# A change to a kernel

A Trainium2 kernel in raw Bass. Each change is traced through the code before it is run; then its result is given, and at the end why.

## The inputs

From the reference program:

~~~python
kernel_name = 'mk_decoder_preln_d1_seqx_r4_41ae4d'
~~~

The reference program's inputs, by name, type and shape:

~~~text
x: float32 [8, 512, 256]
ctx_1024: float32 [8, 64, 256]
mask_SxS2_ik1: int32 [512, 64]
L0_attn_w_q: float32 [16, 64, 256]
L0_attn_w_k: float32 [16, 64, 256]
L0_attn_w_v: float32 [16, 64, 256]
L0_attn_w_o: float32 [1024, 256]
L0_xattn_Wq: float32 [256, 256]
L0_xattn_bq: float32 [256]
L0_xattn_Wk: float32 [256, 256]
L0_xattn_bk: float32 [256]
L0_xattn_Wv: float32 [256, 256]
L0_xattn_bv: float32 [256]
L0_ffn_w1_w: float32 [1024, 256]
L0_ffn_w1_s: float32 [1024]
L0_ffn_w2_w: float32 [1024, 256]
L0_ffn_w2_s: float32 [1024]
L0_ffn_h1_w: float32 [1024, 1024]
L0_ffn_h1_s: float32 [1024]
L0_ffn_h2_w: float32 [1024, 1024]
L0_ffn_h2_s: float32 [1024]
L0_ffn_w3_w: float32 [256, 1024]
L0_ffn_w3_s: float32 [256]
~~~

## The kernel

This version passes the check below. Parts that the changes do not touch are left out, as marked.

~~~python
import concourse.bass as bass
from concourse import mybir
from contextlib import ExitStack
B, T, C, H = 8, 512, 256, 16
NT = 4
NEG = -1e30
EPS = 1e-5
NG, NP = B * H, B * H // 2
class Waits:
    def __init__(self, e):
        self.e, self.at = e, {}
    def wait_ge(self, sem, n):
# ... lines 13 to 36 stand in the diff
    o += [("consts",), ("ln", 0, 0), ("xload", 1), ("xk", 0), ("xk", 1), ("xt", 0, 0), ("xq", 0)]
    o += [("xv", w) for w in range(4)]
    j = 5
    for n, kind in ((0, "xs"), (2, "xe"), (2, "xpt"), (1, "xo"), (0, "ln"), (1, "xt"), (6, None)):
        for _ in range(n):
            o.append(("piece", j))
            j += 1
            if j == 9:
                o.append(("flag", 2))
        if kind in ("ln", "xt"):
            o.append((kind, 0, 1))
# ... lines 48 to 50 left out
    beside = {("w", 7): (("xt", 0),), ("h", 0): (("xq",),), ("h", 1): (("xs",), ("xe",)), ("h", 3): (("xpt",),),
# ... lines 52 to 95 left out
def program(nc, A, out):
    RMAX = bass.bass_isa.ReduceOp.max
    f32, f32r, i32 = mybir.dt.float32, mybir.dt.float32r, mybir.dt.int32
    ACT, ALU, AX = mybir.ActivationFunctionType, mybir.AluOpType, mybir.AxisListType
    root = ExitStack()
    x1_d = nc.dram_tensor("x1_scratch", (B, T, C), f32, kind="Internal").ap()
    x2_d = nc.dram_tensor("x2_scratch", (B, T, C), f32, kind="Internal").ap()
    h_d = nc.dram_tensor("h_scratch", (B, 8, 128, T), f32, kind="Internal").ap()
    x_in = A["x"].rearrange("b (t p) c -> b p t c", p=128)
    x1_v = x1_d.rearrange("b (t p) c -> b p t c", p=128)
    x2_v = x2_d.rearrange("b (t p) c -> b p t c", p=128)
    out_v = out.rearrange("b (t p) c -> b p t c", p=128)
    def sem(name):
        return root.enter_context(nc.semaphore(name))
    def sbf(cx, name, shape, dt=f32):
# ... lines 111 to 138 stand in the diff
    s1c = sbf(root, "s1c", [128, 4, 8])
    s3b = sbf(root, "s3b", [128, 256])
    hw = sbf(root, "hw", [128, 2, 8, 1024], f32r)
    rmax = [sbf(root, f"rmax{i}", [128, 16]) for i in range(2)]
    flag = [sbf(root, f"flag{i}", [128, 2]) for i in range(3)]
    XWq = sbf(root, "XWq", [128, 2, 2, 256], f32r)
    kT = sbf(root, "kT", [128, 2, 2, 512], f32r)
    vT = sbf(root, "vT", [128, 4, 2, 256], f32r)
    bqk = sbf(root, "bqk", [128, 2, 2])
    m01 = sbf(root, "m01", [128, 256])
    mneg = sbf(root, "mneg", [128, 256])
    xs = [sbf(root, f"xs{i}", [128, NT, 256]) for i in range(2)]
# ... lines 151 to 154 left out
    sf = sbf(root, "sf0", [128, 4, 64])
    pf = [sbf(root, f"pf{i}", [128, 4, 128]) for i in range(2)]
    pT = sbf(root, "pT0", [128, 2, 512], f32r)
    sm = sbf(root, "sm0", [128, NT, 9])
    st = sbf(root, "st0", [128, 12])
    gt = [sbf(root, f"gt{i}", [128, 512]) for i in range(2)]
    go = sbf(root, "go", [128, 1024])
    stg = sbf(root, "stg", [128, 1024])
    cx = ExitStack()
    XWk = sbf(cx, "XWk", [128, 2, 2, 256], f32r)
    XWv = sbf(cx, "XWv", [128, 2, 2, 256], f32r)
    ctr = sbf(cx, "ctr", [128, 2, 2, 512], f32r)
# ... lines 167 to 181 stand in the diff
    s_T, s_pthi, s_ptlo = sem("s_T"), sem("s_pthi"), sem("s_ptlo")
    s_av, s_ytmp, s_y = sem("s_av"), sem("s_ytmp"), sem("s_y")
    s_yhi, s_ylo = sem("s_yhi"), sem("s_ylo")
    s_o, s_xacc = sem("s_o"), sem("s_xacc")
    flat = lambda w, i: w[:, i, :, :].rearrange("p k f -> p (k f)")
    own = (slice(0, 64), slice(64, 128))
    OFF = {0: 0, 1: 512, 3: 896, 2: 1024}
# ... lines 189 to 203 stand in the diff
        kind = item[0]
        if kind == "xt":
            return s_xlo, 2 * item[1] + item[2] + 1
        if kind in "kq":
# ... lines 208 to 217 stand in the diff
            e.matmul(dst, whi, xlo, start=False, stop=False)
            return e.matmul(dst, wlo, xhi, start=False, stop=last)
        def beside(item):
            kind, bank = item[0], psum[Gbank[item]]
            if item in before:
                w.wait_ge(*side_done(before[item]))
            if kind == "xt":
                _, b, j = item
                w.wait_ge(s_const, 2)
                w.wait_ge(s_ln, 4 * b + 4)
                for t in range(NT):
                    m = e.transpose(bank[:, t * 128:t * 128 + 128], xn[:, t, j * 128:j * 128 + 128], ident[:, :])
                m.then_inc(s_xnT, 1)
            elif kind in "kq":
                P = item[1]
                b, fs = P // 8, slice(P % 8 * 128, P % 8 * 128 + 128)
                W, X = (Wk if kind == "k" else Wq), XTb[b % 2]
                w.wait_ge(s_alo, K_W if kind == "k" else Q_W)
                w.wait_ge(s_xlo, xT_done(b))
                for c in range(2):
                    m = mm3(bank[:, :], W[:, 0, c, fs], W[:, 1, c, fs], X[:, 0, c, :], X[:, 1, c, :], c == 0, c == 1)
                m.then_inc(s_qk, 1)
            elif kind == "v":
                _, Hf, t = item
                b, hh = divmod(Hf, 2)
                X, ts, fs = XTb[b % 2], slice(t * 128, t * 128 + 128), slice(hh * 512, hh * 512 + 512)
                w.wait_ge(s_alo, V_W)
                w.wait_ge(s_xlo, xT_done(b))
                for c in range(2):
# ... lines 247 to 252 stand in the diff
                w.wait_ge(s_ylo, 2 * Qr + 2)
                for t in (2 * tt, 2 * tt + 1):
                    o, ts = bank[:, t % 2 * 256:t % 2 * 256 + 256], slice(t * 128, t * 128 + 128)
                    for i in range(2):
                        P = 2 * Qr + i
# ... lines 258 to 332 stand in the diff
                _, b, j = item
# ... lines 334 to 347 stand in the diff
                w.wait_ge(s_av, 8 * (Hf - 1))
# ... lines 349 to 378 stand in the diff
        beside(("xt", 0, 1))
        beside(("k", 0))
        piece(2)
        piece(3)
        beside(("q", 0))
        piece(4)
        piece(5)
# ... lines 386 to 413 stand in the diff
        def piece(j):
# ... lines 415 to 428 stand in the diff
            w.wait_ge(s_ln, 4 * b + 1)
            for t in range(NT):
                m = e.bn_aggr(small[:, t, 6:8], small[:, t, 0:6])
            m.then_inc(s_ln, 1)
            w.wait_ge(s_ln, 4 * b + 2)
            e.tensor_scalar(small[:, :, 8:9], small[:, :, 7:8], EPS, None, ALU.add).then_inc(s_ln, 1)
        def ln_norm(b, t0):
# ... lines 436 to 442 stand in the diff
        def beside(item):
            kind, bank = item[0], psum[Gbank[item]]
            if kind == "xt":
                _, b, j = item
                w.wait_ge(s_xhi, 2 * b + j + 1)
# ... lines 448 to 495 stand in the diff
        ln_norm(0, 0)
        ln_norm(0, 2)
        piece(0)
        piece(1)
        beside(("xt", 0, 0))
        beside(("xt", 0, 1))
        beside(("k", 0))
        piece(2)
        piece(3)
        beside(("q", 0))
        piece(4)
        piece(5)
# ... lines 508 to 563 stand in the diff
            if P >= 4:
                w.wait_ge(s_o, 2 * ((P - 4) // 2) + 2)
# ... lines 566 to 577 stand in the diff
                        pattern=[[-1, 128]], channel_multiplier=1).then_inc(s_const, 1)
# ... lines 579 to 615 stand in the diff
    O2 = later_order()
    nth = {}
    for item in O2:
        nth[item] = len([i for i in nth if i[0] == item[0]])
    s_ld2 = [sem(f"s_ld2_{k}") for k in range(6)]
    s_hi2, s_lo2v, s_lo2p = sem("s_hi2"), sem("s_lo2v"), sem("s_lo2p")
    s_cld = [sem(f"s_cld{k}") for k in range(5)]
    s_m01, s_pz = sem("s_m01"), sem("s_pz")
    s_xs = [sem("s_xs0"), sem("s_xs1")]
    s_ln2, s_rstd2 = sem("s_ln2"), sem("s_rstd2")
# ... lines 626 to 679 left out
    for item in O2:
        if item[0] == "w":
            F += [("g", *item[1:]), ("u", *item[1:])]
        elif item[0] in ("h", "gh", "gout"):
            F.append(item)
        elif item[0] in ("xk", "xv", "xs", "xpt"):
            Xi.append(item)
        elif item[0] in ("xt", "xq", "xo"):
# ... lines 688 to 723 left out
    def pe_rest(e, w):
# ... lines 725 to 744 left out
        for item in O2:
# ... lines 746 to 839 left out
            elif kind == "gout":
                b, tt = a
# ... lines 842 to 856 left out
    def act_rest(e, w):
        def copy(dst, src):
            return e.activation(dst, src, ACT.Copy)
        for item in O2:
            kind, *a = item
            if kind == "piece":
                src, hi, lo, tile, k, _ = pieces[a[0]]
                w.wait_ge(s_ld2[k], ld_at[a[0]])
                copy(hi, tile).then_inc(s_hi2, 1)
            elif kind == "xk":
                w.wait_ge(s_xkf, a[0] + 1)
                copy(kT[:, 0, a[0], :], qf[a[0]][:, :]).then_inc(s_xkhi, 1)
            elif kind == "xv":
                w.wait_ge(s_xvf, a[0] + 1)
                copy(vT[:, a[0], 0, :], qf[a[0] % 2][:, 0:256]).then_inc(s_xvhi, 1)
            elif kind == "xt":
                b, which = a
                for j in range(2):
# ... lines 875 to 879 left out
                    copy(XTs[:, 0, j, :], bank2[(*item, j)][:, :]).then_inc(s_x2hi, 1)
            elif kind == "xq":
                b = a[0]
                for m in range(2):
                    w.wait_ge(s_xqf, 2 * b + m + 1)
                    w.wait_ge(s_xS, b)
                    copy(qT[:, 0, m, :], qf[m][:, :]).then_inc(s_xqhi, 1)
            elif kind == "xe":
# ... lines 888 to 892 left out
                for t in range(4):
                    i = e.activation(pf[b % 2][:, t, o:o + 64], sf[:, t, :], ACT.Exp, bias=st[:, t:t + 1], scale=1.0,
                                     accum_out=st[:, 4 + t:5 + t])
                i.then_inc(s_xe, 1)
            elif kind == "xpt":
# ... lines 898 to 900 left out
                copy(pT[:, 0, :], bank2[item][:, :]).then_inc(s_xphi, 1)
            elif kind == "w":
# ... lines 903 to 910 left out
                e.activation(gt[n % 2][:, :], bank2["g", b, m][:, :], ACT.Silu,
                             scale=s1c[:, 0, m:m + 1]).then_inc(s_silu, 1)
                if m not in POOL_HI:
# ... lines 914 to 920 left out
                    copy(Hb[:, 0, m, :], gt[n % 2][:, :]).then_inc(s_hhi[1], 1)
            elif kind == "h":
# ... lines 923 to 929 left out
                e.activation(go_[n % 2], bank2[item][:, :], ACT.Gelu, scale=s1c[:, 2, m:m + 1]).then_inc(s_gelu, 1)
            elif kind == "w3":
                w.wait_ge(s_wl3[a[0]], 16)
                w.wait_ge(s_xS, B)
                w.wait_ge(s_xo, 2 * B)
                copy(w3f[0][:, a[0] * 1024:a[0] * 1024 + 1024], stage3[a[0]]).then_inc(s_w3hi, 1)
            elif kind == "wsplit":
                m = a[0]
                w.wait_ge(s_wl3[m % 2], 16 * (m // 2 + 2))
                w.wait_ge(s_hid, 8 * (B - 1) + m + 1)
                copy(hw[:, 0, m, :], stage3[m % 2]).then_inc(s_w3hi, 1)
            elif kind == "gh":
# ... lines 942 to 945 left out
                if n < 2:
                    w.wait_ge(s_hlo, 8 * B)
                e.activation(gt[n % 2][:, :], bank2[item][:, :], ACT.Gelu,
                             scale=s1c[:, 3, m:m + 1]).then_inc(s_gelu2, 1)
# ... lines 950 to 952 left out
                else:
                    w.wait_ge(s_hid, 8 * B)
                copy(Hb[:, 0, m, :], gt[n % 2][:, :]).then_inc(s_ghi, 1)
    def dve_rest(e, w):
        def minus(dst, x, y):
            return e.tensor_tensor(dst, x, y.bitcast(f32), ALU.subtract)
# ... lines 959 to 964 left out
        for item in O2:
            kind, *a = item
            if kind == "piece":
                src, hi, lo, tile, k, on = pieces[a[0]]
                if on == "v":
                    w.wait_ge(s_hi2, a[0] + 1)
                    minus(lo, tile, hi).then_inc(s_lo2v, 1)
# ... lines 972 to 974 left out
            elif kind == "consts":
# ... lines 976 to 978 left out
                e.tensor_scalar(mneg[:, :], m01[:, :], 1.0, 1e9, ALU.subtract, ALU.mult).then_inc(s_m01, 1)
            elif kind == "ln":
                b, which = a
                at, x = ln_at(b, which), xs[0 if which or not b else 1]
# ... lines 983 to 991 left out
                w.wait_ge(s_ln2, at + 1)
# ... lines 993 to 995 left out
                w.wait_ge(s_ln2, at + 2)
                e.tensor_scalar(sm[:, :, 8:9], sm[:, :, 7:8], EPS, None, ALU.add).then_inc(s_ln2, 1)
# ... lines 998 to 1002 left out
            elif kind == "xk":
# ... lines 1004 to 1009 left out
                e.tensor_scalar(qf[m][:, :], bank2[item][:, :], bqk[:, 1, m:m + 1], None, ALU.add).then_inc(s_xkf, 1)
                w.wait_ge(s_xkhi, m + 1)
                minus(kT[:, 1, m, :], qf[m][:, :], kT[:, 0, m, :]).then_inc(s_xklo, 1)
            elif kind == "xv":
# ... lines 1014 to 1018 left out
                e.tensor_tensor(qf[i % 2][:, 0:256], bank2[item][:, 0:256], bvb, ALU.add).then_inc(s_xvf, 1)
                w.wait_ge(s_xvhi, i + 1)
                minus(vT[:, i, 1, :], qf[i % 2][:, 0:256], vT[:, i, 0, :]).then_inc(s_xvlo, 1)
            elif kind == "xt":
                b, which = a
                for j in range(2):
                    w.wait_ge(s_x2hi, xt_at(b, which) - 1 + j)
                    minus(XTs[:, 1, j, :], bank2[(*item, j)][:, :], XTs[:, 0, j, :]).then_inc(s_x2lo, 1)
            elif kind == "xq":
                b = a[0]
                for m in range(2):
# ... lines 1030 to 1035 left out
                    e.tensor_scalar(qf[m][:, :], bank2[(*item, m)][:, :], bqk[:, 0, m:m + 1], None,
                                    ALU.add).then_inc(s_xqf, 1)
            elif kind == "xs":
# ... lines 1039 to 1043 left out
                e.tensor_tensor(s4, bank2[item][:, 0:256], m01[:, :], ALU.mult).then_inc(s_xmask, 1)
                w.wait_ge(s_xmask, 3 * b + 1)
                e.tensor_tensor(s4, s4, mneg[:, :], ALU.add).then_inc(s_xmask, 1)
                w.wait_ge(s_xmask, 3 * b + 2)
                w.wait_ge(s_xn, 4 * b)
                e.tensor_reduce(st[:, 0:4], sf[:, :, :], AX.X, ALU.max, negate=True).then_inc(s_xmask, 1)
            elif kind == "xe":
                w.wait_ge(s_xe, a[0] + 1)
                e.reciprocal(st[:, 8:12], st[:, 4:8]).then_inc(s_xr, 1)
            elif kind == "xpt":
                w.wait_ge(s_xphi, a[0] + 1)
                minus(pT[:, 1, :], bank2[item][:, :], pT[:, 0, :]).then_inc(s_xplo, 1)
            elif kind == "xo":
                b = a[0]
                w.wait_ge(s_xs[0], 16 * (b + 2))
                for tt in range(2):
                    xv = xs[0][:, 2 * tt:2 * tt + 2, :].rearrange("p t c -> p (t c)")
                    w.wait_ge(s_xo, 2 * b + tt + 1)
                    e.tensor_tensor(xv, xv, bank2[(*item, tt)][:, :], ALU.add).then_inc(s_xacc2, 1)
            elif kind == "w":
# ... lines 1064 to 1069 left out
                e.scalar_tensor_tensor(g[:, :], bank2["u", b, m][:, :], s1c[:, 1, m:m + 1], g[:, :], ALU.mult,
                                       ALU.mult).then_inc(s_h, 1)
                w.wait_ge(*hhi_at(b, m))
                minus(Hb[:, 1, m, :], g[:, :], Hb[:, 0, m, :]).then_inc(s_hlo, 1)
            elif kind == "flag":
                i = 1 if a[0] == 1 else 0
                w.wait_ge(s_rest, seen[2])
                e.tensor_reduce(flag[a[0]][:, 0:1], rmax[i][:, 0:seen[i]], AX.X, ALU.max).then_inc(s_rest, 1)
# ... lines 1078 to 1084 left out
            elif kind == "w3":
                cs = slice(a[0] * 1024, a[0] * 1024 + 1024)
                w.wait_ge(s_w3hi, a[0] + 1)
                minus(w3f[1][:, cs], stage3[a[0]], w3f[0][:, cs]).then_inc(s_w3lo, 1)
            elif kind == "wsplit":
                m = a[0]
                w.wait_ge(s_w3hi, m + 3)
                minus(hw[:, 1, m, :], stage3[m % 2], hw[:, 0, m, :]).then_inc(s_w3lo, 1)
            elif kind == "gsplit":
                b, m = a
                w.wait_ge(s_h2hi, 8 * b + m + 1)
                minus(Gb[1][:, m, :], hl[m % 4], Gb[0][:, m, :]).then_inc(s_h2lo, 1)
            elif kind == "gh":
# ... lines 1098 to 1100 left out
                minus(Hb[:, 1, m, :], gt[n % 2][:, :], Hb[:, 0, m, :]).then_inc(s_glo, 1)
            elif kind == "gout":
                b, tt = a
# ... lines 1104 to 1107 left out
                w.wait_ge(s_final[tt], 16 * b)
                if b == 0:
                    w.wait_ge(s_x2T, 4 * B)
                e.tensor_tensor(o[:, 0:256], bank[:, 0:256], s3b[:, :], ALU.mult)
                e.tensor_tensor(o[:, 256:512], bank[:, 256:512], s3b[:, :], ALU.mult).then_inc(s_fs, 1)
# ... lines 1113 to 1115 left out
                e.tensor_tensor(o, o, xv, ALU.add).then_inc(s_fs, 1)
    def pool_rest(e, w):
# ... lines 1118 to 1121 left out
        for item in O2:
            kind, *a = item
            if kind == "piece":
                src, hi, lo, tile, k, on = pieces[a[0]]
                if on == "p":
                    w.wait_ge(s_hi2, a[0] + 1)
                    e.tensor_tensor(lo, tile, hi.bitcast(f32), ALU.subtract).then_inc(s_lo2p, 1)
# ... lines 1129 to 1134 left out
            elif kind == "xq":
                b = a[0]
                for m in range(2):
                    w.wait_ge(s_xqhi, 2 * b + m + 1)
                    e.tensor_tensor(qT[:, 1, m, :], qf[m][:, :], qT[:, 0, m, :].bitcast(f32),
                                    ALU.subtract).then_inc(s_xqlo, 1)
            elif kind == "xe":
# ... lines 1142 to 1144 left out
                for t in range(4):
                    p = pf[b % 2][:, t, o:o + 64]
                    e.tensor_scalar(p, p, st[:, 8 + t:9 + t], 1.0, ALU.mult, ALU.mult).then_inc(s_xn, 1)
# ... lines 1148 to 1153 left out
            elif kind == "w":
                b, m = a
                n = 8 * b + m
                if m in POOL_HI:
# ... lines 1158 to 1164 left out
                    e.tensor_scalar(Hb[:, 0, m, :], gt[n % 2][:, :], 1.0, 1.0, ALU.mult,
                                    ALU.mult).then_inc(s_hhi[0], 1)
            elif kind == "gsplit":
# ... lines 1168 to 1171 left out
                else:
                    w.wait_ge(s_gu, 16 * B)
                e.tensor_scalar(Gb[0][:, m, :], hl[m % 4], 1.0, 1.0, ALU.mult, ALU.mult).then_inc(s_h2hi, 1)
    def sp_rest(e, w):
        for item in O2:
            kind, *a = item
            if kind == "xload":
# ... lines 1179 to 1182 left out
                w.wait_ge(s_x1st[b % 2], 16 * (b // 2 + 1))
                e.dma_start(xs[i][:, :, :], x1_v[b]).then_inc(s_xs[i], 16)
            elif kind == "piece":
                src, hi, lo, tile, k, _ = pieces[a[0]]
# ... lines 1187 to 1195 left out
            elif kind == "xpt":
# ... lines 1197 to 1202 left out
                e.dma_start(xs[0][:, :, :], x1_v[b]).then_inc(s_xs[0], 16)
# ... lines 1204 to 1218 left out
            elif kind == "w3":
# ... lines 1220 to 1222 left out
                else:
                    w.wait_ge(s_ln2, ln_at(B - 1, 1) + 4)
                    w.wait_ge(s_x2st, 16 * B)
# ... lines 1226 to 1230 left out
            elif kind == "gfetch":
                b, m = a
                n = 8 * b + m
                if n < 4:
                    w.wait_ge(s_xqlo, 2 * B)
                    w.wait_ge(s_xpT, B)
# ... lines 1237 to 1247 left out
            elif kind == "gout":
                b, tt = a
# ... lines 1250 to 1332 left out
~~~

## The check

Each version is built for the chip and then run in the instruction-level simulator with its race detector on. The run must end, and the outputs must be finite and agree with the reference within bounds. A version can fail by a data race, a semaphore race, a deadlock, NaN or inf, wrong values, a read of memory that it has not written, or a refusal by the build. The simulator fills memory that was never written with NaN and refuses most reads of bytes that still belong to an earlier tile.

## Change 1, to the kernel above

~~~diff
--- before.py
+++ after.py
@@ -13,24 +13,25 @@
         if n > self.at.get(sem.name, 0):
             self.at[sem.name] = n
             self.e.wait_ge(sem, n)
-def side_work(g, pos):
-    P, a = divmod(g, 2)
-    b, p = divmod(P, 8)
+def beside_pair(p):
+    b, q = divmod(p, 8)
     out = []
-    if a == 0 and p == 4 and b + 1 < B:
-        out.append(("xt", b + 1, pos))
-    if a == 0 and P + 1 < NP:
-        out.append(("qk"[1 - pos], P + 1))
-    if g == 0:
-        out.append(("v", 0, 1 + pos))
-    if g == 1 and pos == 0:
-        out.append(("v", 0, 3))
-    if a == 1 and pos == 0 and P // 4 + 1 < 2 * B:
-        out.append(("v", P // 4 + 1, p % 4))
-    if pos == 1 and g % 4 == 2 and g >= 6:
-        out.append(("o", (g - 6) // 4, 0))
-    if pos == 1 and g % 4 == 3 and g >= 6:
-        out.append(("o", (g - 7) // 4, 1))
+    if p + 1 < NP:
+        out.append(("k", p + 1))
+    if 2 <= p < NP + 2:
+        out.append(("av", 2 * (p - 2) + 1))
+    if p + 1 < NP:
+        out.append(("q", p + 1))
+    if p == 0:
+        out += [("v", 0, t) for t in (1, 2, 3)]
+    if p // 4 + 1 < 2 * B and p < NP:
+        out.append(("v", p // 4 + 1, p % 4))
+    if 1 <= p < NP + 1:
+        out.append(("av", 2 * (p - 1)))
+    if b + 1 < B and q in (2, 3):
+        out.append(("xt", b + 1, q - 2))
+    if p >= 3:
+        out.append(("o", (p - 3) // 2, (p - 3) % 2))
     return out
 def later_order():
     o = [("xload", 0)] + [("piece", j) for j in range(5)]
@@ -111,28 +112,26 @@
         return cx.enter_context(nc.sbuf_tensor(name, shape, dt))
     psum = [root.enter_context(nc.psum_tensor(f"bank{i}", [128, 512], f32)) for i in range(8)]
     ident = sbf(root, "ident", [128, 128])
-    identr = sbf(root, "identr", [128, 128], f32r)
     half = sbf(root, "half", [128, NT])
     cx = ExitStack()
-    cmask = sbf(cx, "cmask", [128, 128])
-    cmaskr = sbf(cx, "cmaskr", [128, 128], f32r)
+    cmask = sbf(cx, "cmask", [128, 512])
     Wq = sbf(cx, "Wq", [128, 2, 2, 1024], f32r)
     Wk = sbf(cx, "Wk", [128, 2, 2, 1024], f32r)
     Wv = sbf(cx, "Wv", [128, 2, 2, 1024], f32r)
     Wo = sbf(cx, "Wo", [128, 2, 8, 256], f32r)
     XTb = [sbf(cx, f"XT{i}", [128, 2, 2, 512], f32r) for i in range(2)]
-    Kb = [sbf(cx, f"K{i}", [128, 2, 2, 512], f32r) for i in range(2)]
+    Kb = [sbf(cx, f"K{i}", [128, 2, 512], f32r) for i in range(2)]
     Qb = [sbf(cx, f"Q{i}", [128, 2, 512], f32r) for i in range(2)]
     Vb = [sbf(cx, f"V{i}", [128, NT, 4, 256], f32r) for i in range(2)]
-    Pb = [sbf(cx, f"P{i}", [128, 1280]) for i in range(2)]
+    Pb = [sbf(cx, f"P{i}", [128, 2, 1280]) for i in range(2)]
     PTb = [sbf(cx, f"PT{i}", [128, 2, 1280], f32r) for i in range(2)]
     Yb = [sbf(cx, f"Y{i}", [128, 2, 512], f32r) for i in range(4)]
     Yf = sbf(cx, "Yf0", [128, 512])
     ytmp = sbf(cx, "ytmp", [128, 512])
-    xb = [sbf(cx, f"x{i}", [128, NT, 256]) for i in range(2)]
+    xb = [sbf(cx, f"x{i}", [128, NT, 256]) for i in range(3)]
     xn = sbf(cx, "xn", [128, NT, 256])
     small = sbf(cx, "lnsmall", [128, NT, 9])
-    stats = [sbf(cx, f"stats{i}", [128, 12]) for i in range(4)]
+    stats = [sbf(cx, f"stats{i}", [128, 24]) for i in range(4)]
     cx.close()
     w1 = sbf(root, "w1", [128, 2, 2, 1024], f32r)
     w2 = sbf(root, "w2", [128, 2, 2, 1024], f32r)
@@ -167,15 +166,14 @@
     more = [sbf(cx, f"stage{i}", [128, 1024]) for i in range(4)]
     cx.close()
     Hb = sbf(root, "Hb", [128, 2, 8, 512], f32r)
-    s_const, s_identr = sem("s_const"), sem("s_identr")
-    s_xld = [sem("s_xld0"), sem("s_xld1")]
+    s_const = sem("s_const")
+    s_xld = [sem(f"s_xld{k}") for k in range(3)]
     s_x1st = [sem("s_x1st0"), sem("s_x1st1")]
-    s_ald = [sem(f"s_ald{k}") for k in range(3)]
+    s_ald = [sem(f"s_ald{k}") for k in range(4)]
     s_ahi, s_alo = sem("s_ahi"), sem("s_alo")
     s_ln, s_rstd = sem("s_ln"), sem("s_rstd")
     s_xnT, s_xhi, s_xlo = sem("s_xnT"), sem("s_xhi"), sem("s_xlo")
     s_qk, s_qkhi, s_qklo = sem("s_qk"), sem("s_qkhi"), sem("s_qklo")
-    s_kswap = [sem("s_kswap0"), sem("s_kswap1")]
     s_v, s_vhi, s_vlo = sem("s_v"), sem("s_vhi"), sem("s_vlo")
     s_S, s_max, s_exp = sem("s_S"), sem("s_max"), sem("s_exp")
     s_recip, s_norm = sem("s_recip"), sem("s_norm")
@@ -189,15 +187,14 @@
     POFF = {3: 0, 2: 512, 1: 896, 0: 1152}
     GROUPS = [[2], [1, 3], [0]]
     apieces = []
-    atiles = [Pb[0][:, 0:1024], Pb[1][:, 0:1024], xb[1][:, :, :].rearrange("p t c -> p (t c)")]
+    atiles = [Pb[i // 2][:, i % 2, 0:1024] for i in range(4)]
     for name, W, scale in (("wk", Wk, 1.0), ("wq", Wq, 0.125), ("wv", Wv, 1.0), ("wo", Wo, 1.0)):
         for c in range(2):
             cs = slice(c * 1024, c * 1024 + 1024)
             apieces.append((A[name][:, cs], flat(W, 0)[:, cs], flat(W, 1)[:, cs], scale))
     K_W, Q_W, V_W, O_W = 2, 4, 6, 8
     first = [("xt", 0, 0), ("xt", 0, 1), ("k", 0), ("q", 0), ("v", 0, 0)]
-    side = first + [i for g in range(NG + 2) for pos in (0, 1) for i in side_work(g, pos)]
-    side += [("o", 31, 0), ("o", 31, 1)][len([i for i in side if i[0] == "o" and i[1] == 31]):]
+    side = first + [i for p in range(NP + 3) for i in beside_pair(p)]
     Gbank = {item: 6 + n % 2 for n, item in enumerate(side)}
     before = {item: side[n - 2] for n, item in enumerate(side) if n >= 2}
     def side_done(item):
@@ -208,10 +205,19 @@
             return s_qklo, 2 * item[1] + 1 + (kind == "q")
         if kind == "v":
             return s_vlo, 4 * item[1] + item[2] + 1
+        if kind == "av":
+            return s_y, item[1] + 1
         return s_xacc, 2 * item[1] + item[2] + 1
     def xT_done(b):
         return 2 * b + 2
-    SD = {3: 1, 2: 2, 1: 3, 0: 4}
+    def at_S(P, i):
+        return 4 * P + 4 - i
+    def at_exp(P, i, a):
+        return 8 * P + 2 * (3 - i) + a + 1
+    def at_norm(P, i, a):
+        return 8 * P + (2 * a + 4 - i if i >= 2 else 4 + 2 * a + 2 - i)
+    def Sbank(P, i, a):
+        return psum[2 * ((3 - i) % 2) + a]
     def pe_attention(e, w):
         def mm3(dst, whi, wlo, xhi, xlo, first, last):
             e.matmul(dst, whi, xhi, start=first, stop=False)
@@ -247,6 +253,20 @@
                     m = mm3(bank[:, :], X[:, 0, c, ts], X[:, 1, c, ts], Wv[:, 0, c, fs], Wv[:, 1, c, fs],
                             c == 0, c == 1)
                 m.then_inc(s_v, 1)
+            elif kind == "av":
+                g = item[1]
+                P, a = divmod(g, 2)
+                Hf = P // 4
+                V, PT = Vb[Hf % 2], PTb[g % 2]
+                w.wait_ge(s_vlo, 4 * Hf + 4)
+                w.wait_ge(s_ptlo, 3 * g + 3)
+                n = 0
+                for j in range(4):
+                    for part in range(2):
+                        n += 1
+                        m = e.matmul(bank[:, 128 * j:512], V[:, j, P % 4, a * 128:a * 128 + 128],
+                                     PT[:, part, OFF[j]:OFF[j] + 512 - 128 * j], start=n == 1, stop=n == 8)
+                m.then_inc(s_av, 1)
             else:
                 _, Qr, tt = item
                 w.wait_ge(s_alo, O_W)
@@ -258,75 +278,69 @@
                         Y = Yb[P % 4]
                         m = mm3(o, Y[:, 0, ts], Y[:, 1, ts], Wo[:, 0, P % 8, :], Wo[:, 1, P % 8, :], i == 0, i == 1)
                 m.then_inc(s_o, 1)
-        def scores(g, i):
-            P, a = divmod(g, 2)
-            k = 4 * g + 3 - i
-            bank, n, qs = psum[k % 3], 128 * (i + 1), slice(i * 128, i * 128 + 128)
+        def scores(P, i):
+            n, qs = 128 * (i + 1), slice(i * 128, i * 128 + 128)
             Q, K = Qb[P % 2], Kb[P % 2]
             w.wait_ge(s_qklo, 2 * P + 2)
-            w.wait_ge(s_kswap[P % 2], 32 * (P // 2 + 1))
-            w.wait_ge(s_exp, k - 2)
-            for o in range(2):
-                e.matmul(bank[:, 0:n], Q[:, a, qs], K[:, o, a, 0:n], start=o == 0, stop=False)
-            w.wait_ge(s_identr, 2)
-            e.matmul(bank[:, n - 128:n], identr[:, :], cmaskr[:, :], start=False, stop=True).then_inc(s_S, 1)
+            w.wait_ge(s_max, 2 * at_S(P, i) - 4)
+            for k, (x, y) in enumerate(((0, 0), (0, 1), (1, 0))):
+                for a in range(2):
+                    m = e.matmul(Sbank(P, i, a)[:, 0:n], Q[own[a], x, qs], K[own[a], y, 0:n], start=k == 0,
+                                 stop=k == 2)
+            m.then_inc(s_S, 1)
         def transposes(g, u):
             k = 3 * g + u
-            bank, Pt, at = psum[3 + k % 2], Pb[g % 2], 0
+            bank, Pt, at = psum[4 + k % 2], Pb[g // 2 % 2][:, g % 2, :], 0
             w.wait_ge(s_ptlo, k - 1)
             for j in GROUPS[u]:
                 for i in range(j, 4):
-                    w.wait_ge(s_norm, 4 * g + SD[i])
+                    w.wait_ge(s_norm, at_norm(g // 2, i, g % 2))
                     m = e.transpose(bank[:, at:at + 128], Pt[:, POFF[i] + j * 128:POFF[i] + j * 128 + 128],
                                     ident[:, :])
                     at += 128
             m.then_inc(s_T, 1)
-        def av(g):
-            P, a = divmod(g, 2)
-            Hf = P // 4
-            bank, V, PT = psum[5], Vb[Hf % 2], PTb[g % 2]
-            w.wait_ge(s_vlo, 4 * Hf + 4)
-            w.wait_ge(s_y, g)
-            w.wait_ge(s_ptlo, 3 * g + 3)
-            n = 0
-            for j in range(4):
-                for part in range(2):
-                    n += 1
-                    m = e.matmul(bank[:, 128 * j:512], V[:, j, P % 4, a * 128:a * 128 + 128],
-                                 PT[:, part, OFF[j]:OFF[j] + 512 - 128 * j], start=n == 1, stop=n == 8)
-            m.then_inc(s_av, 1)
         for item in first:
             beside(item)
-        for g in range(NG + 2):
-            cur, prev = g < NG, 1 <= g <= NG
-            if prev:
-                transposes(g - 1, 0)
-            if cur:
-                scores(g, 3)
-            if g >= 2:
-                av(g - 2)
-            if cur:
-                scores(g, 2)
-                scores(g, 1)
-            if prev:
-                transposes(g - 1, 1)
-            for item in side_work(g, 0):
+        for p in range(NP + 3):
+            cur, prev = p < NP, 1 <= p <= NP
+            todo = {i: [s for s in beside_pair(p) if s[0] == i] for i in ("k", "av", "q", "v", "xt", "o")}
+            late = [s for s in todo["av"] if s[1] % 2]
+            early = [s for s in todo["av"] if s[1] % 2 == 0]
+            if cur:
+                scores(p, 3)
+            if prev:
+                transposes(2 * p - 2, 0)
+            for item in todo["k"] + late:
                 beside(item)
             if cur:
-                scores(g, 0)
-            if prev:
-                transposes(g - 1, 2)
-            for item in side_work(g, 1):
+                scores(p, 2)
+            if prev:
+                transposes(2 * p - 2, 1)
+            for item in todo["q"]:
                 beside(item)
-        for item in [i for i in side[-2:] if i[:2] == ("o", 31) and i not in side_work(NG, 1) + side_work(NG + 1, 1)]:
-            beside(item)
+            if prev:
+                transposes(2 * p - 2, 2)
+            if cur:
+                scores(p, 1)
+            for item in todo["v"] + early:
+                beside(item)
+            if prev:
+                transposes(2 * p - 1, 0)
+            if cur:
+                scores(p, 0)
+            if prev:
+                transposes(2 * p - 1, 1)
+            for item in todo["xt"] + todo["o"]:
+                beside(item)
+            if prev:
+                transposes(2 * p - 1, 2)
     def act_attention(e, w):
         def copy(dst, src, scale=1.0):
             return e.activation(dst, src, ACT.Copy, scale=scale)
         def piece(j):
             src, hi, lo, scale = apieces[j]
-            w.wait_ge(s_ald[j % 3], 16 * (j // 3 + 1))
-            copy(hi, atiles[j % 3], scale).then_inc(s_ahi, 1)
+            w.wait_ge(s_ald[j % 4], 16 * (j // 4 + 1))
+            copy(hi, atiles[j % 4], scale).then_inc(s_ahi, 1)
         def beside(item):
             kind, bank = item[0], psum[Gbank[item]]
             if kind == "xt":
@@ -334,14 +348,13 @@
                 w.wait_ge(s_xnT, 2 * b + j + 1)
                 if b >= 2:
                     w.wait_ge(s_qk, 16 * (b - 1))
+                    w.wait_ge(s_v, 8 * (b - 1))
                 copy(XTb[b % 2][:, 0, j, :], bank[:, :]).then_inc(s_xhi, 1)
             elif kind in "kq":
                 P = item[1]
                 w.wait_ge(s_qk, 2 * P + 1 + (kind == "q"))
-                w.wait_ge(s_S, 8 * (P - 1))
-                T1 = Kb[P % 2][:, 0] if kind == "k" else Qb[P % 2][:, :, :]
-                copy(T1[own[0], 0, :], bank[own[0], :])
-                copy(T1[own[1], 1, :], bank[own[1], :]).then_inc(s_qkhi, 1)
+                w.wait_ge(s_S, 4 * (P - 1))
+                copy((Kb if kind == "k" else Qb)[P % 2][:, 0, :], bank[:, :]).then_inc(s_qkhi, 1)
             elif kind == "v":
                 _, Hf, t = item
                 w.wait_ge(s_v, 4 * Hf + t + 1)
@@ -349,30 +362,25 @@
                 v4 = Vb[Hf % 2][:, t, :, :].rearrange("p q (s d) -> p q s d", d=64)
                 src = bank[:, :].rearrange("p (q a d) -> p q a d", q=4, a=2)
                 copy(v4[:, :, 0:4:3, :], src).then_inc(s_vhi, 1)
-        def exp(g, i):
-            k = 4 * g + 3 - i
-            n, Pt, st_ = 128 * (i + 1), Pb[g % 2], stats[g % 4]
-            w.wait_ge(s_max, k + 1)
-            w.wait_ge(s_T, 3 * (g - 1))
-            if g < 2:
-                w.wait_ge(s_alo, 7 + g)
-            e.activation(Pt[:, POFF[i]:POFF[i] + n], psum[k % 3][:, 0:n], ACT.Exp, bias=st_[:, i:i + 1], scale=1.0,
-                         accum_out=st_[:, 4 + i:5 + i]).then_inc(s_exp, 1)
+            elif kind == "av":
+                g = item[1]
+                main, other = own[g % 2], own[1 - g % 2]
+                w.wait_ge(s_av, g + 1)
+                w.wait_ge(s_y, g)
+                copy(ytmp[main, :], bank[other, :]).then_inc(s_ytmp, 1)
+        def exp(P, i, a):
+            n, st_ = 128 * (i + 1), stats[P % 4]
+            k = 2 * (3 - i) + a
+            p = Pb[P % 2][:, a, POFF[i]:POFF[i] + n]
+            w.wait_ge(s_max, at_exp(P, i, a))
+            e.activation(p, p, ACT.Exp, bias=st_[:, k:k + 1], scale=-1.0,
+                         accum_out=st_[:, 8 + k:9 + k]).then_inc(s_exp, 1)
         def pt_high(g, u):
             k = 3 * g + u
             at, base = 128 * sum(4 - j for j in GROUPS[u]), OFF[GROUPS[u][0]]
             w.wait_ge(s_T, k + 1)
             w.wait_ge(s_av, g - 1)
-            copy(PTb[g % 2][:, 0, base:base + at], psum[3 + k % 2][:, 0:at]).then_inc(s_pthi, 1)
-        def y_other(g):
-            main, other = (own[0], own[1]) if g % 2 == 0 else (own[1], own[0])
-            w.wait_ge(s_av, g + 1)
-            w.wait_ge(s_y, g)
-            copy(ytmp[main, :], psum[5][other, :]).then_inc(s_ytmp, 1)
-        w.wait_ge(s_const, 2)
-        copy(identr[:, :], ident[:, :]).then_inc(s_identr, 1)
-        w.wait_ge(s_const, 5)
-        copy(cmaskr[:, :], cmask[:, :]).then_inc(s_identr, 1)
+            copy(PTb[g % 2][:, 0, base:base + at], psum[4 + k % 2][:, 0:at]).then_inc(s_pthi, 1)
         piece(0)
         piece(1)
         beside(("xt", 0, 0))
@@ -386,28 +394,46 @@
         beside(("v", 0, 0))
         piece(6)
         piece(7)
-        for g in range(NG + 2):
-            cur, prev = g < NG, 1 <= g <= NG
-            if prev:
-                pt_high(g - 1, 0)
-            if g >= 2:
-                y_other(g - 2)
-            if cur:
-                exp(g, 3)
-            if prev:
-                pt_high(g - 1, 1)
-            if cur:
-                exp(g, 2)
-            for item in side_work(g, 0):
+        for p in range(NP + 3):
+            cur, prev = p < NP, 1 <= p <= NP
+            todo = {i: [s for s in beside_pair(p) if s[0] == i] for i in ("k", "av", "q", "v", "xt")}
+            late = [s for s in todo["av"] if s[1] % 2]
+            early = [s for s in todo["av"] if s[1] % 2 == 0]
+            if prev:
+                pt_high(2 * p - 2, 0)
+            if cur:
+                exp(p, 3, 0)
+            for item in todo["k"]:
                 beside(item)
             if cur:
-                exp(g, 1)
-            if prev:
-                pt_high(g - 1, 2)
-            for item in side_work(g, 1):
+                exp(p, 3, 1)
+            for item in late:
                 beside(item)
-            if cur:
-                exp(g, 0)
+            if prev:
+                pt_high(2 * p - 2, 1)
+            if cur:
+                exp(p, 2, 0)
+                exp(p, 2, 1)
+            for item in todo["q"]:
+                beside(item)
+            if prev:
+                pt_high(2 * p - 2, 2)
+            if cur:
+                exp(p, 1, 0)
+                exp(p, 1, 1)
+            for item in todo["v"] + early:
+                beside(item)
+            if prev:
+                pt_high(2 * p - 1, 0)
+            if cur:
+                exp(p, 0, 0)
+                exp(p, 0, 1)
+            if prev:
+                pt_high(2 * p - 1, 1)
+            for item in todo["xt"]:
+                beside(item)
+            if prev:
+                pt_high(2 * p - 1, 2)
     def dve_attention(e, w):
         def minus(dst, a, b):
             return e.tensor_tensor(dst, a, b.bitcast(f32), ALU.subtract)
@@ -415,14 +441,14 @@
             src, hi, lo, scale = apieces[j]
             w.wait_ge(s_ahi, j + 1)
             if scale != 1.0:
-                m = e.scalar_tensor_tensor(lo, atiles[j % 3], scale, hi.bitcast(f32), ALU.mult, ALU.subtract)
+                m = e.scalar_tensor_tensor(lo, atiles[j % 4], scale, hi.bitcast(f32), ALU.mult, ALU.subtract)
             else:
-                m = minus(lo, atiles[j % 3], hi)
+                m = minus(lo, atiles[j % 4], hi)
             m.then_inc(s_alo, 1)
         def ln_sums(b, t0):
-            w.wait_ge(s_xld[b % 2], 16 * (b // 2 + 1))
+            w.wait_ge(s_xld[b % 3], 16 * (b // 3 + 1))
             for t in range(t0, t0 + 2):
-                m = e.bn_stats(small[:, t, 0:6], xb[b % 2][:, t, :])
+                m = e.bn_stats(small[:, t, 0:6], xb[b % 3][:, t, :])
             if t0:
                 m.then_inc(s_ln, 1)
         def ln_scale(b):
@@ -436,7 +462,7 @@
             w.wait_ge(s_rstd, b + 1)
             w.wait_ge(s_xnT, 2 * b)
             for t in range(t0, t0 + 2):
-                m = e.tensor_scalar(xn[:, t, :], xb[b % 2][:, t, :], small[:, t, 6:7], small[:, t, 8:9],
+                m = e.tensor_scalar(xn[:, t, :], xb[b % 3][:, t, :], small[:, t, 6:7], small[:, t, 8:9],
                                     ALU.subtract, ALU.mult)
             if t0:
                 m.then_inc(s_ln, 1)
@@ -448,48 +474,50 @@
                 minus(XTb[b % 2][:, 1, j, :], bank[:, :], XTb[b % 2][:, 0, j, :]).then_inc(s_xlo, 1)
             elif kind in "kq":
                 P = item[1]
+                T1 = (Kb if kind == "k" else Qb)[P % 2]
                 w.wait_ge(s_qkhi, 2 * P + 1 + (kind == "q"))
-                if kind == "k" and P >= 2:
-                    w.wait_ge(s_kswap[P % 2], 32 * (P // 2))
-                T1 = Kb[P % 2][:, 0] if kind == "k" else Qb[P % 2][:, :, :]
-                minus(T1[own[1], 0, :], bank[own[0], :], T1[own[0], 0, :])
-                minus(T1[own[0], 1, :], bank[own[1], :], T1[own[1], 1, :]).then_inc(s_qklo, 1)
+                minus(T1[:, 1, :], bank[:, :], T1[:, 0, :]).then_inc(s_qklo, 1)
             elif kind == "v":
                 _, Hf, t = item
                 w.wait_ge(s_vhi, 4 * Hf + t + 1)
                 v4 = Vb[Hf % 2][:, t, :, :].rearrange("p q (s d) -> p q s d", d=64)
                 src = bank[:, :].rearrange("p (q a d) -> p q a d", q=4, a=2)
                 minus(v4[:, :, 1:3, :], src, v4[:, :, 0:4:3, :]).then_inc(s_vlo, 1)
+            elif kind == "av":
+                g = item[1]
+                main = own[g % 2]
+                w.wait_ge(s_ytmp, g + 1)
+                w.wait_ge(s_ylo, g // 2)
+                e.tensor_tensor(Yf[main, :], bank[main, :], ytmp[main, :], ALU.add).then_inc(s_y, 1)
             else:
                 _, Qr, tt = item
                 b = Qr // 4
-                xt = xb[b % 2][:, 2 * tt:2 * tt + 2, :].rearrange("p t c -> p (t c)")
+                xt = xb[b % 3][:, 2 * tt:2 * tt + 2, :].rearrange("p t c -> p (t c)")
                 w.wait_ge(s_o, 2 * Qr + tt + 1)
                 w.wait_ge(s_ln, 4 * b + 4)
                 if Qr % 4:
                     w.wait_ge(s_xacc, 2 * Qr + tt - 1)
                 e.tensor_tensor(xt, xt, bank[:, :], ALU.add).then_inc(s_xacc, 1)
-        def row_max(g, i):
-            k = 4 * g + 3 - i
-            w.wait_ge(s_S, k + 1)
-            w.wait_ge(s_norm, 4 * (g - 3))
-            e.tensor_reduce(stats[g % 4][:, i:i + 1], psum[k % 3][:, 0:128 * (i + 1)], AX.X, ALU.max,
-                            negate=True).then_inc(s_max, 1)
-        def recip(g, i0):
-            st_ = stats[g % 4]
-            w.wait_ge(s_exp, 4 * g + SD[i0])
-            e.reciprocal(st_[:, 8 + i0:10 + i0], st_[:, 4 + i0:6 + i0]).then_inc(s_recip, 1)
+        def row_max(P, i, a):
+            n, k = 128 * (i + 1), 2 * (3 - i) + a
+            w.wait_ge(s_S, at_S(P, i))
+            w.wait_ge(s_norm, 8 * (P - 3))
+            w.wait_ge(s_T, 6 * (P - 1))
+            w.wait_ge(s_const, 5)
+            if P < 2:
+                w.wait_ge(s_alo, 2 * P + a + 5)
+            e.tensor_tensor_reduce(Pb[P % 2][:, a, POFF[i]:POFF[i] + n], Sbank(P, i, a)[:, 0:n], cmask[:, 512 - n:512],
+                                   -1.0, 3.0e38, ALU.add, ALU.min, stats[P % 4][:, k:k + 1]).then_inc(s_max, 1)
+        def recip(P, i0):
+            st_, k = stats[P % 4], 0 if i0 == 2 else 4
+            w.wait_ge(s_exp, at_exp(P, i0, 1))
+            e.reciprocal(st_[:, 16 + k:20 + k], st_[:, 8 + k:12 + k]).then_inc(s_recip, 1)
         def pt_low(g, u):
             k = 3 * g + u
             at, base = 128 * sum(4 - j for j in GROUPS[u]), OFF[GROUPS[u][0]]
             PT = PTb[g % 2]
             w.wait_ge(s_pthi, k + 1)
-            minus(PT[:, 1, base:base + at], psum[3 + k % 2][:, 0:at], PT[:, 0, base:base + at]).then_inc(s_ptlo, 1)
-        def y_sum(g):
-            main = own[g % 2]
-            w.wait_ge(s_ytmp, g + 1)
-            w.wait_ge(s_ylo, g // 2)
-            e.tensor_tensor(Yf[main, :], psum[5][main, :], ytmp[main, :], ALU.add).then_inc(s_y, 1)
+            minus(PT[:, 1, base:base + at], psum[4 + k % 2][:, 0:at], PT[:, 0, base:base + at]).then_inc(s_ptlo, 1)
         ln_sums(0, 0)
         ln_sums(0, 2)
         ln_scale(0)
@@ -508,56 +536,72 @@
         beside(("v", 0, 0))
         piece(6)
         piece(7)
-        for g in range(NG + 2):
-            cur, prev = g < NG, 1 <= g <= NG
-            b, h = divmod(g, H)
+        for p in range(NP + 3):
+            cur, prev = p < NP, 1 <= p <= NP
+            b, q = divmod(p, 8)
             ahead = b + 1 < B
-            if prev:
-                recip(g - 1, 0)
-                pt_low(g - 1, 0)
-            if ahead and h == 8:
+            todo = {i: [s for s in beside_pair(p) if s[0] == i] for i in ("k", "av", "q", "v", "xt", "o")}
+            late = [s for s in todo["av"] if s[1] % 2]
+            early = [s for s in todo["av"] if s[1] % 2 == 0]
+            if cur:
+                row_max(p, 3, 0)
+            if prev:
+                pt_low(2 * p - 2, 0)
+            if cur:
+                row_max(p, 3, 1)
+            for item in todo["k"] + late:
+                beside(item)
+            if cur:
+                row_max(p, 2, 0)
+                row_max(p, 2, 1)
+            if prev:
+                pt_low(2 * p - 2, 1)
+            for item in todo["q"]:
+                beside(item)
+            if cur:
+                recip(p, 2)
+            if prev:
+                pt_low(2 * p - 2, 2)
+            if cur:
+                row_max(p, 1, 0)
+                row_max(p, 1, 1)
+            if ahead and q == 1:
+                ln_sums(b + 1, 0)
+                ln_sums(b + 1, 2)
+            for item in todo["v"] + early:
+                beside(item)
+            if ahead and q == 1:
+                ln_scale(b + 1)
+            if prev:
+                pt_low(2 * p - 1, 0)
+            if cur:
+                row_max(p, 0, 0)
+                row_max(p, 0, 1)
+            if ahead and q == 2:
+                ln_norm(b + 1, 0)
                 ln_norm(b + 1, 2)
-            if cur:
-                row_max(g, 3)
-            if g >= 2:
-                y_sum(g - 2)
-            if cur:
-                row_max(g, 2)
-                row_max(g, 1)
-            if prev:
-                pt_low(g - 1, 1)
-            if cur:
-                recip(g, 2)
-            for item in side_work(g, 0):
+            if prev:
+                pt_low(2 * p - 1, 1)
+            if cur:
+                recip(p, 0)
+            for item in todo["xt"] + todo["o"]:
                 beside(item)
-            if ahead and h == 6:
-                ln_sums(b + 1, 0)
-            if ahead and h == 7:
-                ln_scale(b + 1)
-            if cur:
-                row_max(g, 0)
-            if prev:
-                pt_low(g - 1, 2)
-            for item in side_work(g, 1):
-                beside(item)
-            if ahead and h == 6:
-                ln_sums(b + 1, 2)
-            if ahead and h == 7:
-                ln_norm(b + 1, 0)
-        for item in [i for i in side[-2:] if i[:2] == ("o", 31) and i not in side_work(NG, 1) + side_work(NG + 1, 1)]:
-            beside(item)
+            if prev:
+                pt_low(2 * p - 1, 2)
     def pool_attention(e, w):
         def rstd(b):
             w.wait_ge(s_ln, 4 * b + 3)
             w.wait_ge(s_const, 3)
             e.tensor_tensor(small[:, :, 8:9], small[:, :, 8:9], half[:, :].rearrange("p (t o) -> p t o", o=1),
                             ALU.pow).then_inc(s_rstd, 1)
-        def normalise(g, i0):
-            Pt, st_ = Pb[g % 2], stats[g % 4]
-            w.wait_ge(s_recip, 2 * g + 1 + (i0 == 0))
-            for i in (i0 + 1, i0):
-                p = Pt[:, POFF[i]:POFF[i] + 128 * (i + 1)]
-                e.tensor_scalar(p, p, st_[:, 8 + i:9 + i], 1.0, ALU.mult, ALU.mult).then_inc(s_norm, 1)
+        def normalise(P, i0):
+            st_ = stats[P % 4]
+            w.wait_ge(s_recip, 2 * P + 1 + (i0 == 0))
+            for a in range(2):
+                for i in (i0 + 1, i0):
+                    k = 16 + 2 * (3 - i) + a
+                    p = Pb[P % 2][:, a, POFF[i]:POFF[i] + 128 * (i + 1)]
+                    e.tensor_scalar(p, p, st_[:, k:k + 1], 1.0, ALU.mult, ALU.mult).then_inc(s_norm, 1)
         def y_split(P):
             Y = Yb[P % 4]
             w.wait_ge(s_y, 2 * P + 2)
@@ -566,12 +610,6 @@
             e.tensor_scalar(Y[:, 0, :], Yf[:, :], 1.0, 1.0, ALU.mult, ALU.mult).then_inc(s_yhi, 1)
             w.wait_ge(s_yhi, P + 1)
             e.tensor_tensor(Y[:, 1, :], Yf[:, :], Y[:, 0, :].bitcast(f32), ALU.subtract).then_inc(s_ylo, 1)
-        def swap(P):
-            K = Kb[P % 2]
-            w.wait_ge(s_qklo, 2 * P + 1)
-            w.wait_ge(s_S, 8 * (P - 1))
-            for a in range(2):
-                e.dma_start(K[own[1 - a], 1], K[own[a], 0]).then_inc(s_kswap[P % 2], 16)
         e.memset(ident[:, :], 0.0).then_inc(s_const, 1)
         w.wait_ge(s_const, 1)
         e.affine_select(out=ident[:, :], in_=ident[:, :], compare_op=ALU.not_equal, fill=1.0, base=0,
@@ -579,37 +617,34 @@
         e.memset(half[:, :], -0.5).then_inc(s_const, 1)
         e.memset(cmask[:, :], 0.0).then_inc(s_const, 1)
         w.wait_ge(s_const, 4)
-        e.affine_select(out=cmask[:, :], in_=cmask[:, :], compare_op=ALU.is_ge, fill=NEG, base=0,
+        e.affine_select(out=cmask[:, 384:512], in_=cmask[:, 384:512], compare_op=ALU.is_ge, fill=NEG, base=0,
                         pattern=[[-1, 128]], channel_multiplier=1).then_inc(s_const, 1)
         rstd(0)
-        swap(0)
-        for g in range(NG + 2):
-            b, h = divmod(g, H)
-            if 1 <= g <= NG:
-                normalise(g - 1, 0)
-            if g >= 2 and g % 2 == 1:
-                y_split((g - 2) // 2)
-            if g < NG:
-                normalise(g, 2)
-            if b + 1 < B and h == 7:
+        for p in range(NP + 3):
+            b, q = divmod(p, 8)
+            if 1 <= p <= NP:
+                normalise(p - 1, 0)
+            if 2 <= p < NP + 2:
+                y_split(p - 2)
+            if p < NP:
+                normalise(p, 2)
+            if b + 1 < B and q == 1:
                 rstd(b + 1)
-            if g % 2 == 0 and g // 2 + 1 < NP:
-                swap(g // 2 + 1)
     def sp_attention(e, w):
         def piece(j):
-            w.wait_ge(s_alo, j - 2)
-            e.dma_start(atiles[j % 3], apieces[j][0]).then_inc(s_ald[j % 3], 16)
+            w.wait_ge(s_alo, j - 3)
+            e.dma_start(atiles[j % 4], apieces[j][0]).then_inc(s_ald[j % 4], 16)
         e.dma_start(xb[0][:, :, :], x_in[0]).then_inc(s_xld[0], 16)
         for j in range(8):
             piece(j)
-        w.wait_ge(s_alo, 6)
-        e.dma_start(xb[1][:, :, :], x_in[1]).then_inc(s_xld[1], 16)
+        for b in (1, 2):
+            e.dma_start(xb[b][:, :, :], x_in[b]).then_inc(s_xld[b], 16)
         for b in range(B):
             w.wait_ge(s_xacc, 8 * b + 8)
-            e.dma_start(x1_v[b], xb[b % 2][:, :, :]).then_inc(s_x1st[b % 2], 16)
-            if b + 2 < B:
+            e.dma_start(x1_v[b], xb[b % 3][:, :, :]).then_inc(s_x1st[b % 2], 16)
+            if b + 3 < B:
                 w.wait_ge(s_x1st[b % 2], 16 * (b // 2 + 1))
-                e.dma_start(xb[b % 2][:, :, :], x_in[b + 2]).then_inc(s_xld[b % 2], 16)
+                e.dma_start(xb[b % 3][:, :, :], x_in[b + 3]).then_inc(s_xld[b % 3], 16)
     def attention_over(w):
         w.wait_ge(s_xacc, 8 * B)
         w.wait_ge(s_x1st[(B - 1) % 2], 16 * ((B + 1) // 2))
~~~

### Trace

**Step 1. The hunks.**
- `side_work` becomes `beside_pair(p)`, one list per head pair; `("av", g)` becomes a side item.
- Buffers: `identr` and `cmaskr` go. `cmask` becomes [128,512], `Kb` halves, `Pb` doubles, `xb` has three tiles, and `stats` is 24 wide.
- Semaphores: `s_identr` and `s_kswap` go; `s_xld` has three entries, `s_ald` four.
- `atiles` are four slices of `Pb`. New helpers are `at_S`, `at_exp`, `at_norm` and `Sbank`.
- PE: scores are per pair into banks 0-3, transposes use banks 4-5, and av uses banks 6-7.
- ACT: whole-tile K/Q copies, in-place `exp` from `Pb`, av as a side item, new loop.
- DVE: `row_max` through `tensor_tensor_reduce`, new `recip`, new loop.
- Pool: `normalise` per pair, `swap` removed, mask in columns 384:512.
- SP: four staging tiles, three x tiles.

**Step 2. Space.** Attention layout per partition, in bytes: ident and half 528; cmask 2048; Wq, Wk, Wv 49152; Wo 16384; XT 16384; K 8192; Q 8192; V 32768; P 20480; PT 20480; Y 16384; Yf and ytmp 4096; xb 12288; xn 4096; small 144; stats 384. The sum is 212000. The Trainium skill's SBUF page gives about 208 KiB usable, or about 212,800 bytes. That leaves about 800 bytes, enough for modest padding of the small tensors. The later layout's total cannot be formed, but its root part shrinks by 512.

**Step 3. Scores arithmetic.** Do the three products suffice without `swap`? `T1[:, 0, :]` holds the high part and `T1[:, 1, :]` the low. The pairs `((0, 0), (0, 1), (1, 0))` give hi·hi, hi·lo and lo·hi, each over the 64 rows of `own[a]`. The two row halves go to `psum[2 * ((3 - i) % 2) + a]`, different banks, so the row-tile collision rule on the PSUM page is respected. Each bank has its own start at k == 0.

**Step 4. Score bank reuse.** The wait is `s_max >= 2 * at_S(P, i) - 4`. For P=1, i=3 it is 6: the six reductions through i=1 of pair 0, the previous users of banks 0 and 1. DVE emits (3,0),(3,1),(2,0)... so the count names the right reads. ACT no longer reads these banks.

**Step 5. Softmax path.** `tensor_tensor_reduce` forms -(S + mask), with its minimum as the statistic. `exp` with scale -1 and that bias gives exp(S + mask - max). `cmask[:, 512 - n:512]` puts the triangle on the last 128 columns. One input is in PSUM and one in SBUF, within the one-PSUM-input rule; the output is SBUF. `s_const >= 5` covers the mask. Staging overlap: `s_alo >= 2 * P + a + 5` gives 5, 6, 7, 8 for slices 0..3, whose last pieces are 4..7. Old probabilities: `s_T >= 6 * (P - 1)` covers all six transposes of pair P-2.

**Step 6. Normalise and transposes.** Pool's order for i0=2 is (a0: 3, 2), (a1: 3, 2), counts 1..4; `2 * a + 4 - i` gives 1, 2, 3, 4. For i0=0, counts are 5..8, as the second branch gives. `recip` writes columns 16-19, then 20-23, the ones `normalise` reads.

**Step 7. Side order and banks 6/7.** `beside_pair` lists k, late av, q, v, early av, xt, o. PE and DVE visit in that order; ACT does too, without o. Av values run 0, then 1, 2, then 3, 4, so `s_y >= g + 1` counts correctly. `Yf` reuse is closed by `s_ylo >= g // 2`.

**Step 8. V buffers: is the old wait still reachable?** In ACT's "v" branch the unchanged line after `w.wait_ge(s_v, 4 * Hf + t + 1)` is `w.wait_ge(s_av, 8 * (Hf - 1))`. For Hf=0 and 1 it is at most zero. The first real use is `("v", 2, 0)`, from `out.append(("v", p // 4 + 1, p % 4))` at p=4. It needs `s_av >= 8`, so av for g=0..7 must be done.

Av items emitted:
- p=1: g=0
- p=2: g=1, 2
- p=3: g=3, 4
- p=4: late g=5, early g=6
- p=5: late g=7

So g=7 stands in the following trip. Could PE run ahead to it while ACT stays at the wait?

**Step 9. Following the cycle.** PE's av branch has `w.wait_ge(s_ptlo, 3 * g + 3)`, which is 24 for g=7. The increments 22, 23 and 24 come from DVE's `pt_low(7, 0..2)`, each after `w.wait_ge(s_pthi, k + 1)` with k=21..23. Those `s_pthi` increments come from ACT's `pt_high(2 * p - 1, ...)` at p=4. In ACT's loop they follow `for item in todo["v"] + early: beside(item)`. ACT's queue is strict FIFO, so with ACT held at `("v", 2, 0)`, `s_pthi` stays at 21 at most.

The cycle is: ACT v(2,0) needs av(7); av(7) needs pt_low(7,2); pt_low(7,2) needs pt_high(7,2); pt_high(7,2) stands behind v(2,0) on ACT. PE could at best reach `s_av` = 7.

**Step 10. Could `Waits` drop that wait?** It skips only when n is no larger than the last value waited for on that engine. Before this point ACT has waited on `s_av` for `g + 1` = 6 at the late av(5), and `g - 1` = 5 in `pt_high(6, ...)`. Eight is larger, so the wait is issued. In the old loop `("v", 2, 0)` came at g=9, where `av(7)` had been issued earlier in the same trip and pt_high(7,·) earlier still, so the threshold was just reached.

**Step 11. Remaining places.** K/Q reuse: `s_S >= 4 * (P - 1)` covers pair P-2. Staging: `s_alo >= j - 3` frees the slice of piece j-4. `xb[1]` and `xb[2]` no longer overlap staging, so their early loads need no wait. Reloading x for b+3 waits for the store on `s_x1st[b % 2]`. Transposes wait for `s_ptlo >= k - 1`, right for two alternating banks. No unordered access was found in pairs 0 to 3.

**Step 12. Weighing.** The cycle in step 9 is independent of timing and comes at p=4, well before the end of attention. Smaller uncertainties are the margin of about 800 bytes and the build's view of `tensor_tensor_reduce`, neither contradicted by printed lines. The forecast is that the run stops with ACT waiting for `s_av` to reach 8 while PE waits for `s_ptlo`.

Verdict before the run: it deadlocks (chance of passing: 3 in 100).

### Result

The version deadlocked.

~~~text
DeadlockException: Deadlock detected!
simulate(): machine quiescent with 54 timeline(s) still parked — deadlock:
  core 0 I-10416: parked on SemWait { wait: SyncWait { sync_type: semaphore, id: 122, ant_name: Some("s_vlo"), wait_mode: sem_ge_imm, wait_value: Some(9), wait_reg: None }, receive_overhead_ns: 29 }
  core 0 I-2062: parked on SemWait { wait: SyncWait { sync_type: semaphore, id: 131, ant_name: Some("s_av"), wait_mode: sem_ge_imm, wait_value: Some(8), wait_reg: None }, receive_overhead_ns: 8 }
~~~

## Trying a fix

Steps 8 and 9 found it: `s_av` 8 is ACT at `("v", 2, 0)`, which `p // 4 + 1` places a trip before `av(7)`. `s_vlo` 9 is PE at `("o", 0, 1)`, two side items later, wanting that bank. The V items must stand one trip later.

~~~diff
--- before.py
+++ after.py
@@ -25,6 +25,6 @@
     if p == 0:
         out += [("v", 0, t) for t in (1, 2, 3)]
-    if p // 4 + 1 < 2 * B and p < NP:
-        out.append(("v", p // 4 + 1, p % 4))
+    if p >= 1 and (p - 1) // 4 + 1 < 2 * B:
+        out.append(("v", (p - 1) // 4 + 1, (p - 1) % 4))
     if 1 <= p < NP + 1:
         out.append(("av", 2 * (p - 1)))
~~~

`("v", Hf, 0)` now stands at p = 4 * Hf - 3, after that trip's late av, which brings `s_av` to 8 * (Hf - 1). `("v", Hf, 3)` falls at 4 * Hf, before the first av needing it. The last V item stands at p = 60, and space is unchanged. XT reuse still holds. The main risk is hidden: stores 5 and 7 share `s_x1st[1]` without a wait between them, harmless if SP waits for the total of 64 ahead of any later wait for 48. Chance of passing: 77 in 100.

The patched version passed the check.

The pass confirms that moving the V items one trip later cures the fault; the patched version was not run on a chip. No wait is added or loosened. What it gives up is lead: `("v", Hf, 3)` now stands one trip before `("av", 8 * Hf)`, where it stood two before. The pass does not tell why stores 5 and 7 on `s_x1st[1]` are harmless, since that rests on left-out lines.

## Why change 1 failed

The rule comes from the code: a wait for work that is queued behind it, directly or through another engine, is never met. In the old kernel `av(7)` preceded the same V item in the trip g=9, and its `pt_high` calls came earlier still. A chip would hang too (not run); the Trainium skill's page on debugging hangs lists unsatisfiable semaphore waits as a cause.

The trace in hindsight. The forecast was right and by the real cause: steps 8 to 10 decided it.

Step 12 is false in "while PE waits for `s_ptlo`": PE stops earlier, at the bank wait on `s_vlo` ahead of `("o", 0, 1)`, and never reaches av 7. The dependence through `s_ptlo` in step 9 is true of the code but is not the wait reported.

The failing run already showed that the build accepts the space and `tensor_tensor_reduce`. The pass of the patched version adds that the check finds no second fault behind the deadlock.

To carry over. When a rescheduled loop moves work between trips, recount each kept buffer-release wait: neither the work that meets it nor anything which that work needs may stand behind it on its own queue, or on another engine's queue behind a wait that itself depends on it, such as the wait for a side item two places back.
